# A change to a kernel

A Trainium2 kernel in raw Bass. Each change is traced through the code before it is run; then its result is given, and at the end why.

## The inputs

From the reference program:

~~~python
kernel_name = 'mk_lm_tower_d2_tok_ids256_r4_230e69'
~~~

The reference program's inputs, by name, type and shape:

~~~text
x: int32 [2, 1024]
L0_tok_W: float32 [50257, 64]
L0_attn_Wq: float32 [64, 64]
L0_attn_Wkv: float32 [128, 64]
L0_attn_Wproj: float32 [64, 64]
L0_attn_bproj: float32 [64]
L0_ffn_ln1_w: float32 [64]
L0_ffn_ln2_w: float32 [64]
L0_ffn_wq: float32 [64, 64]
L0_ffn_wk: float32 [32, 64]
L0_ffn_wv: float32 [32, 64]
L0_ffn_wo: float32 [64, 64]
L0_ffn_router_w: float32 [8, 64]
L0_ffn_w1: float32 [8, 170, 64]
L0_ffn_w2: float32 [8, 64, 170]
L0_ffn_w3: float32 [8, 170, 64]
L1_attn_u_w: float32 [192, 64]
L1_attn_u_b: float32 [192]
L1_attn_v_w: float32 [192, 64]
L1_attn_v_b: float32 [192]
L1_attn_o_w: float32 [64, 192]
L1_attn_o_b: float32 [64]
L1_attn_t_w: float32 [64, 64]
L1_attn_t_b: float32 [64]
L1_attn_pos_w: float32 [8, 1]
L1_attn_pos_b: float32 [8]
L1_attn_rpe_lw: float32 [3, 8, 8]
L1_attn_rpe_lb: float32 [3, 8]
L1_attn_out_w: float32 [192, 8]
L1_attn_out_b: float32 [192]
L1_ffn_weight: float32 [64, 64]
L1_ffn_bias: float32 [64]
~~~

## The kernel

This version passes the check below. Parts that the changes do not touch are left out, as marked.

~~~python
from contextlib import ExitStack
import numpy as np
import concourse.bass as bass
from concourse import mybir
F32 = mybir.dt.float32
F32R = mybir.dt.float32r
BF16 = mybir.dt.bfloat16
I32 = mybir.dt.int32
ALU = mybir.AluOpType
ACT = mybir.ActivationFunctionType
AXX = mybir.AxisListType.X
P = 128
B, N, C = 2, 1024, 64
NT = N // P
H1 = 8
NH, NKV, HD = 4, 2, 16
NE, HID = 8, 170
NPAIR = NE // 2
# ... lines 19 to 22 left out
L = N // 2
NB = N // L
NW = 3
STREAMS = 3
V_TILES = (0, 2, 1, 3, 4, 6, 5, 7)
STREAM_WINDOW = (1, 2, 0)
NU = L // 2 // P
NM = L // P
NK = L // P
CONSTANTS = {n: i + 1 for i, n in enumerate(("geo_zero", "geo_ones", "va1_ones", "va2_zero", "va2_ones", "wst_zero",
                                             "wpc_zero"))}
NORMS = {"var1": 1, "var2": 2, "msq2": 3, "var2b": 4, "var3": 5, "var3b": 6, "var4": 7,
         "std1": 1, "std2": 2, "rms2": 3, "rms2b": 4, "std3": 5, "rms3b": 6, "std4": 7}
EARLY_AF = 5
GR = R + 1
NEG = -1.0e30
NTERM = 6
Q_SLOTS = ((1, 4, 1), (4, 6, 1), (0, 1, 1))
K_SLOTS = ((0, 5, 2), (1, 6, 4), (3, 4, 1))
# ... lines 42 to 47 stand in the diff
LAG = 4
GSLOTS = LAG + 1
ALL_PAIRS = 4 * NPAIR
SUMMED = ALL_PAIRS - 2
DUOS = {(n, n3): None for n in range(ALL_PAIRS) for n3 in range(3)}
DUOS[4, 1], DUOS[5, 1] = 0, 1
for _d in range(2, ALL_PAIRS // 2 - 1):
    DUOS[2 * _d + 2, 1] = _d
DUOS[ALL_PAIRS - 1, 2] = ALL_PAIRS // 2 - 1
TOP_UNITS = [(0, 0, (0, 1, 2, 3)), (0, 1, (0, 1)), (0, 1, (2, 3)), (1, 1, (0, 1)), (1, 1, (2, 3)), (1, 0, (0, 1, 2, 3))]
def row_items(c, heads):
    items = []
    if c == 1:
        items += [(i, (hh,), 0, 512, 0) for i in range(4) for hh in heads]
# ... lines 62 to 66 left out
ROW_ITEMS = [row_items(c, heads) for _, c, heads in TOP_UNITS]
# ... lines 68 to 107 left out
WCOLS = {}
_at = 0
for _n, _w in (("q1", P), ("kv1", 2 * P), ("proj1", P), ("q2", P), ("q2r", P), ("k2", 64), ("k2r", 64), ("v2", 64),
               ("wo2", P), ("v3", 2 * D1), ("u3", 2 * D1), ("o3", 3 * P), ("t3", P), ("w4", P),
               ("bproj", P), ("ub", 2 * D1), ("vb", 2 * D1), ("ob", 1), ("tb", P), ("b4", P), ("ln2", P),
# ... lines 113 to 116 left out
RCOLS = {}
# ... lines 118 to 129 left out
NSPLIT = ECOLS["rt"][1]
def spread(v, dim, n):
    v = v.unsqueeze(dim)
    shape = list(v.shape)
    shape[dim] = n
    return v.broadcast_to(shape)
def build(nc, idx, emb, pe, wpack, rpack, epack, ident, bfc, rope, tm, tu, tk, out):
    with ExitStack() as ctx:
# ... lines 138 to 141 left out
        ps = ctx.enter_context(nc.psum_tensor("ps", [P, 8, 512], F32))
# ... lines 143 to 152 left out
        xc = sb("xc", [P, NT, B, C])
        sq = sb("sq", [P, NT, B, C])
        x1 = sb("x1", [P, NT, B, C])
        xT = sb("xT", [P, N])
        st = sb("st", [P, 12, NT * B])
        rw = sb("rw", [P, 8, NT * B * NE])
        def W(name, lo=0, hi=None):
            a, b = WCOLS[name]
            return w[:, a + lo:(b if hi is None else a + hi)]
# ... lines 162 to 164 left out
        def E(name, lo=0, hi=None):
# ... lines 166 to 175 left out
        def plan(region, *parts):
            at, views = 0, []
# ... lines 178 to 199 left out
        us, vs, osp, prd = plan(arena, ([NT, 384], F32), ([NT, 384], F32), ([NB * NK, 2, 384], F32), ([4, 2, 384], F32))
        _, yT3 = plan(arena, ([NT, 384], F32), ([NT, 3, P], F32))
# ... lines 202 to 205 left out
        tmp = sb("tmp", [P, N])
# ... lines 207 to 212 left out
        halves = sb("halves", [P, 8])
# ... lines 214 to 223 left out
        veo, vsum, y3, ssum = plan(share, ([2, NB, NU, 384], F32), ([2, NU, 384], F32), ([2, 384], F32), ([2, 2, 384], F32))
# ... lines 225 to 230 left out
        def S(name):
            if name not in names:
                names[name] = sem(name)
            return names[name]
        def mm(o, l, r, start=True, stop=True, **kw):
            return nc.tensor.matmul(o, l, r, start=start, stop=stop, **kw)
        block = ctx.enter_context(nc.Block())
        @block.sync
        def _(sp):
# ... lines 240 to 248 left out
            at = 3 * P + B * NPAIR * P
            for b in range(B):
                sp.dma_start(kst[MROW:KROWS, b * NKV:b * NKV + NKV].rearrange("p g t -> p (g t)").rearrange("p (n t) -> p n t", t=P),
                             spread(bfc[0:65:32, at:at + P], 1, NKV * N // P)).then_inc(ld_ones, 16)
            for a, (lo, hi) in enumerate(SLICES):
                sp.wait_ge(gathered[a], 16 * B * (hi - lo))
# ... lines 255 to 262 left out
            def stack_q(b, c, hh, done):
                at = 16 * (b * NH + hh)
                sp.dma_start(qst[0:MROW, c, b * NH + hh],
                             pieces_q[c][at:at + 16].rearrange("p n t -> p (n t)")).then_inc(S("stacks%d" % done), 16)
            def stack_k(b, c, g, done):
                at = 64 * c + 16 * (b * NKV + g)
                sp.dma_start(kst[0:MROW, b * NKV + g, c * 512:(c + 1) * 512],
                             pieces_k[at:at + 16].rearrange("p n t -> p (n t)")).then_inc(S("stacks%d" % done), 16)
# ... lines 271 to 299 left out
            for a in range(2):
                sp.wait_ge(S("final%d" % a), 1)
                sp.dma_start(out[:, a * 512:(a + 1) * 512],
                             sq[:, 4 * a:4 * a + 4].rearrange("p j b c -> p (j b c)")).then_inc(S("stored"), 16)
            sp.wait_ge(S("stored"), 32)
        @block.gpsimd
        def _(pool):
            def step(ins):
                chain[0] += 1
                ins.then_inc(pool_chain, 1)
                pool.wait_ge(pool_chain, chain[0])
# ... lines 311 to 322 left out
            nc.gpsimd.memset(halves[:], 0.5).then_inc(S("halves"), 1)
# ... lines 324 to 328 left out
            for a, (lo, hi) in enumerate(SLICES):
                pool.wait_ge(gathered[a], 16 * B * (hi - lo))
            pool.wait_ge(S("constants"), CONSTANTS["va2_ones"])
            def duplicate(n):
                pcs, (first, end, by), value = ((pieces_q0, Q_SLOTS[0], 1), (pieces_k, K_SLOTS[0], 2), (pieces_q1, Q_SLOTS[0], 5))[n]
                pool.wait_ge(S("rounded"), value)
                nc.gpsimd.tensor_copy(pcs[:, first + by:end:by], spread(pcs[:, first], 1, 2)).then_inc(S("copies"), 1)
            def split_low(lo, hi):
                nc.gpsimd.tensor_tensor(e_lo[:, lo:hi], e_raw[:, lo:hi], e_hi[:, lo:hi].bitcast(F32), ALU.subtract).then_inc(S("e_low"), 1)
# ... lines 338 to 352 left out
            pool.wait_ge(S("af_done"), 2 * NK + 2)
            split_low(LOW_CUTS[2], NSPLIT)
            def late_constants():
# ... lines 356 to 359 left out
                bias = W("ub", 0, 4 * D1).rearrange("p (x b c) -> p x b c", x=2, b=B)[0:96, :, 0]
                left = xc[0:96].rearrange("p j b c -> p (j b c)")[:, 0:2 * D1].rearrange("p (x c) -> p x c", x=2)
                pool.wait_ge(S("constants"), CONSTANTS["wpc_zero"])
                step(nc.gpsimd.tensor_copy(uvb[:], bias))
                step(nc.gpsimd.tensor_tensor(left, bias, uvb[:], ALU.subtract))
                step(nc.gpsimd.tensor_copy(uvb[32:64], left[32:64]))
                step(nc.gpsimd.tensor_copy(uvb[64:96], left[64:96]))
                step(nc.gpsimd.tensor_tensor(left[64:96], left[64:96], uvb[64:96], ALU.subtract))
                nc.gpsimd.tensor_copy(uvb[64:96], left[64:96]).then_inc(S("bias_pieces"), 1)
                pool.wait_ge(S("bias_pieces"), 1)
            def top_pieces(m):
# ... lines 371 to 380 left out
                step(nc.gpsimd.tensor_tensor(x, x, pcs[:, 0], ALU.subtract))
                step(nc.gpsimd.tensor_copy(pcs[:, 1], x))
                nc.gpsimd.tensor_tensor(pcs[:, 2], x, pcs[:, 1], ALU.subtract).then_inc(S("top_pieces"), 1)
# ... lines 384 to 414 left out
            for n in range(STREAMS * NK):
                kt, x = n // STREAMS, n % STREAMS
                pool.wait_ge(S("prd"), 2 * (n + 1))
                if x < 2:
                    dst = osp[:, (1 - x) * NK + kt]
                else:
                    dst = ssum[:, kt % 2]
                    if kt >= 2:
                        pool.wait_ge(S("spectra0"), kt - 1)
                        pool.wait_ge(S("spectra1"), kt - 1)
                p1, p2 = prd[:, 2 * (n % 2)], prd[:, 2 * (n % 2) + 1]
                nc.gpsimd.tensor_tensor(dst[:, 0], p1[:, 0], p1[:, 1], ALU.subtract).then_inc(S("part"), 1)
                nc.gpsimd.tensor_tensor(dst[:, 1], p2[:, 0], p2[:, 1], ALU.add).then_inc(S("part"), 1)
                if x == 2:
# ... lines 429 to 441 stand in the diff
        @block.tensor
        def _(pe):
            def transposes(src, banks, ready, done, values=(1, 2)):
                for j in range(NT):
                    if j % 4 == 0:
                        pe.wait_ge(ready, values[j // 4])
                    ins = nc.tensor.transpose(ps[:, banks + j // 4, (j % 4) * P:(j % 4 + 1) * P],
                                              src[:, j].rearrange("p b c -> p (b c)"), idt[:])
                    if j % 4 == 3:
                        ins.then_inc(done, 1)
            def projection(x, weights, banks, done):
                for j in range(NT):
                    if j % 4 == 0:
                        pe.wait_ge(S(x + ("_lo", "_hi")[j // 4]), 1)
                    ins = mm(ps[:, banks + j // 4, (j % 4) * P:(j % 4 + 1) * P], xT[:, j * P:(j + 1) * P], W(weights))
                    if j % 4 == 3:
                        ins.then_inc(done, 1)
            def keep_warm(n, bank):
                for _ in range(n):
                    mm(ps[:, bank], ident_b, bfc_s[:, 0:512])
            pe.wait_ge(ld_rp, 16)
            pe.wait_ge(ld_id, 16)
            for i in range(LAYERS + 1):
                pe.wait_ge(S("r_sq"), i + 1)
                mm(ps[:, 0, 0:2 * P], RP("ones"), rh[:, 1]).then_inc(S("r_ss"), 1)
                if i < LAYERS:
                    pe.wait_ge(S("r_act"), i + 1)
                    mm(ps[:, 1, 0:2 * P], RP("l%d" % i), rh[:, 3]).then_inc(S("r_lin"), 1)
                if i == LAYERS - 1:
                    pe.wait_ge(ld_bf, 16)
                    keep_warm(2, 7)
            transposes(sq, 2, S("n1"), S("T1"))
            pe.wait_ge(ld_w, 16)
            for c in range(2):
                pe.wait_ge(S(("xT1_lo", "xT1_hi")[c]), 1)
                mm(ps[:, 4 + c], W("q1"), xT[:, c * 512:(c + 1) * 512]).then_inc(S("q1"), 1)
            KVB = (0, 1, 2, 3)
            for j in range(NT):
                mm(ps[:, KVB[j // 2], (j % 2) * 256:(j % 2 + 1) * 256], xT[:, j * P:(j + 1) * P], W("kv1")).then_inc(S("kv1"), 1)
            keep_warm(6, 6)
# ... lines 482 to 485 left out
            for j in range(NT):
# ... lines 487 to 489 left out
                ins = mm(ps[:, 6, 0:P + 1], kf1[:, j].rearrange("p b c -> p (b c)"), va1[:, j, 0:P + 1],
# ... lines 491 to 494 left out
            for j in range(NT):
                ins = mm(ps[:, j // 2, (j % 2) * 256:(j % 2) * 256 + 144], qf1[:, j * P:(j + 1) * P], cbd[:])
                if j % 4 == 3:
                    ins.then_inc(S("nd1"), 1)
            keep_warm(4, 6)
            transposes(sq, 4, S("attn1"), S("T1b"))
# ... lines 501 to 503 left out
            for s in range(2):
                for q in range(NM):
                    ins = mm(ps[32 * q:32 * q + 32, 4 + s], geo[:, s, q, :], tm_s[:, s, q, :], tile_position=(0, 32 * q))
                ins.then_inc(S("gf"), 1)
            for q in range(NM):
                a = RCOLS["alt"][0] + 2 * q
                ins = mm(ps[32 * q:32 * q + 32, 6, 0:2], geo[:, 0, q, :], rp[:, a:a + 2], tile_position=(0, 32 * q))
# ... lines 511 to 523 left out
            def queries(c, banks):
                pe.wait_ge(S(("xT2_lo", "xT2_hi")[c]), 1)
                for x, name in enumerate(("q2", "q2r")):
                    mm(ps[:, banks + x], W(name), xT[:, c * 512:(c + 1) * 512]).then_inc(S("qk2"), 1)
# ... lines 528 to 561 left out
            def score_rows(m, n):
                b, c, _ = TOP_UNITS[m]
                i, heads, key0, wd, part = ROW_ITEMS[m][n]
# ... lines 565 to 574 left out
            def top_transpose(m):
# ... lines 576 to 578 left out
                mm(ps[0:n, bank, 0:P], mpc[:, m % 2, 0:n], ident_b).then_inc(S("ring"), 1)
            def score_cols(n):
                k, j = COL_STEPS[n]
                b, c, hp = COL_UNITS[k]
                if n == 0:
                    pe.wait_ge(S("af_done"), 2 * NK + 1)
# ... lines 585 to 687 left out
            def spread_weights(n):
# ... lines 689 to 694 left out
                mm(ps[:, 7], selw(b, pr), wst[:, hf * 512:(hf + 1) * 512]).then_inc(S("wbp"), 1)
# ... lines 696 to 741 left out
            for n, (t, pr) in enumerate(order):
# ... lines 743 to 749 left out
                if n == LAG - 1:
                    pe.wait_ge(S("wpc"), 3)
                    for j in range(NT):
                        ins = mm(ps[0:96, 6 + j // 4, (j % 4) * P:(j % 4 + 1) * P], wpc[:, j].rearrange("p q e -> p (q e)"), ident_b)
                    ins.then_inc(S("wT"), 1)
            last_experts_out()
            keep_warm(22, 6)
            transposes(x1, 2, S("n3"), S("T3"))
            def uv(n):
                tile = V_TILES[n] if n < NT else n - NT
                at = (tile // 4) * L + (1 - tile // 2 % 2) * (L // 2) + tile % 2 * P
                bank = 4 + 2 * (n % 2) if n < NT else 6
                for b in range(B):
                    mm(ps[:, bank + b, 0:D1], xT[64 * b:64 * b + 64, at:at + P],
                       W(("v3", "u3")[n // NT], b * D1, (b + 1) * D1)[64 * b:64 * b + 64],
                       start=True, stop=False, tile_position=(64 * b, 0), skip_group_check=True)
                for b in range(B):
                    ins = mm(ps[:, bank + b, 0:D1], one_rows, uvb[:, 1 - n // NT], start=False, stop=True, skip_group_check=True)
                ins.then_inc(S("uv"), 1)
            pe.wait_ge(S("bias_pieces"), 1)
            for n in range(NT):
                if n >= 2:
                    pe.wait_ge(S("uv_silu"), n - 1)
# ... lines 773 to 775 left out
            pe.wait_ge(S("uv_silu"), NT)
            uv(NT)
            pe.wait_ge(ld_u, 32)
            for n in range(STREAMS * NK):
                kt, x = n // STREAMS, n % STREAMS
# ... lines 781 to 784 left out
                for s in range(2):
                    for u in range(NU):
                        ins = mm(ps[:, 2 * (n % 3) + s, 0:384], tu_s[:, s, u, kt * P:(kt + 1) * P],
                                 vsum[:, s, u] if x == 2 else veo[:, s, x, u], start=(u == 0), stop=(u == NU - 1))
                ins.then_inc(S("spec"), 1)
                if 1 <= n < NT:
                    pe.wait_ge(S("uv_silu"), NT + n)
                    uv(NT + n)
            pe.wait_ge(ld_k, 32)
            def back_transposes(unit):
                if unit == 0:
                    pe.wait_ge(S("prd"), 2 * STREAMS * NK)
                for k in range(2):
                    n = 2 * unit + k
                    pe.wait_ge(S("y3"), n + 1)
                    if n >= 2:
                        pe.wait_ge(S("yT3"), n - 1)
                    for c in range(3):
                        ins = nc.tensor.transpose(ps[:, 4 + n % 2, c * P:(c + 1) * P],
                                                  y3[:, n % 2, c * P:(c + 1) * P], idt[:])
                    ins.then_inc(S("yTp"), 1)
            def output_projection(blk, k):
# ... lines 807 to 817 stand in the diff
            def last_projection(a):
                pe.wait_ge(S("h_centred"), a + 1)
                for j in range(4):
                    ins = nc.tensor.transpose(ps[:, 2 + a, j * P:(j + 1) * P], xc[:, 4 * a + j].rearrange("p b c -> p (b c)"), idt[:])
                ins.then_inc(S("T4"), 1)
                pe.wait_ge(S("xT4"), a + 1)
                for j in range(4 * a, 4 * a + 4):
                    ins = mm(ps[:, 4 + a, (j % 4) * P:(j % 4 + 1) * P], xT[:, j * P:(j + 1) * P], W("w4"))
                ins.then_inc(S("o4"), 1)
            for unit in range(NB * NU):
                blk, u = unit // NU, unit % NU
                if unit < 2:
                    pe.wait_ge(S("prd"), 2 * (STREAMS * NK - 2 + unit))
                else:
                    pe.wait_ge(S("inv_read"), unit - 1)
                for kt in range(NK):
                    pe.wait_ge(S("spectra%d" % blk), kt + 1)
# ... lines 835 to 854 stand in the diff
            chain = [0]
            def step(ins):
                chain[0] += 1
                ins.then_inc(act_chain, 1)
                act.wait_ge(act_chain, chain[0])
            def evac(bank, done_wait, value, out_sem, scale=None):
                act.wait_ge(done_wait, value)
                if scale is None:
                    nc.scalar.copy(xT[:, 0:512], ps[:, bank]).then_inc(out_sem, 1)
                else:
                    nc.scalar.activation(xT[:, 0:512], ps[:, bank], ACT.Copy, scale=scale).then_inc(out_sem, 1)
            def squares(i, src):
                for a in range(2):
                    act.wait_ge(S("centred"), 2 * (i - 1 - (i > 2)) + a + 1)
                    nc.scalar.activation(sq[:, 4 * a:4 * a + 4], src[:, 4 * a:4 * a + 4], ACT.Square).then_inc(S("squared"), 1)
            loads = [0]
            def next_function(func):
                nc.scalar.activation(unused[:, loads[0]:loads[0] + 1], idt[0:1, 0:1], func)
                loads[0] += 1
            act.wait_ge(ld_id, 16)
            next_function(ACT.Sqrt)
            def first_squares(a):
                lo, hi = SLICES[a]
                act.wait_ge(S("first_centred"), a + 1)
                nc.scalar.activation(sq[:, lo:hi], xc[:, lo:hi], ACT.Square).then_inc(S("first_squared"), 1)
            act.wait_ge(ld_rp, 16)
            nc.scalar.activation(rh[:, 0], RP("lag"), ACT.Identity, scale=RP("pw"), bias=RP("pb")).then_inc(S("r_h"), 1)
            for i in range(LAYERS):
# ... lines 883 to 885 left out
                nc.scalar.activation(rh[:, 2], ps[:, 0, 0:2 * P], ACT.Sqrt, scale=1.0 / R).then_inc(S("r_rms"), 1)
# ... lines 887 to 894 left out
            nc.scalar.activation(st[:, 3], st[:, 2], ACT.Sqrt).then_inc(S("roots"), 1)
            act.wait_ge(S("r_ss"), LAYERS + 1)
            nc.scalar.activation(rh[:, 2], ps[:, 0, 0:2 * P], ACT.Sqrt, scale=1.0 / R).then_inc(S("r_rms"), 1)
            evac(2, S("T1"), 1, S("xT1_lo"))
            next_function(ACT.Exp)
            act.wait_ge(S("qmin"), 1)
            nc.scalar.activation(qf1[:], tmp[:], ACT.Exp).then_inc(S("qexp"), 1)
# ... lines 902 to 904 left out
            for a in range(2):
                act.wait_ge(S("kf1"), a + 1)
                nc.scalar.copy(va1[:, 4 * a:4 * a + 4, 0:P].rearrange("p j (b c) -> p j b c", b=B),
                               ps[:, 2 * a:2 * a + 2].rearrange("p a (g b k c) -> p (a g) b k c", g=2, b=B, k=2)[:, :, :, 1, :]).then_inc(S("va1"), 1)
            next_function(ACT.Sqrt)
            evac(4, S("T1b"), 1, S("xT1b_lo"))
            def squares_of(i, a):
                act.wait_ge(S("centred"), 2 * (i - 1 - (i > 2)) + a + 1)
                nc.scalar.activation(sq[:, 4 * a:4 * a + 4], xc[:, 4 * a:4 * a + 4], ACT.Square).then_inc(S("squared"), 1)
            squares_of(1, 0)
            for s in range(2):
                act.wait_ge(S("gf"), s + 1)
                nc.scalar.copy(gt[:, s], ps[:, 4 + s]).then_inc(S("gt_done"), 1)
            nc.scalar.copy(gt2[:, 1:P], ps[:, 4, 1:P]).then_inc(S("gt_done"), 1)
            act.wait_ge(S("gf"), 3)
            nc.scalar.copy(gt2[:, 0:1], ps[:, 6, 0:1]).then_inc(S("gt_done"), 1)
# ... lines 921 to 926 left out
            for n in range(EARLY_AF):
                af_copy(n, (2, 6, 4)[n % 3])
                if n == 0:
                    act.wait_ge(S("mean_squares"), NORMS["var2"])
                    nc.scalar.activation(st[:, 3], st[:, 2], ACT.Sqrt).then_inc(S("roots"), 1)
                if n == 1:
                    act.wait_ge(S("mean_squares"), NORMS["msq2"])
                    nc.scalar.activation(st[:, 6], st[:, 5], ACT.Sqrt).then_inc(S("roots"), 1)
            evac(2, S("T2"), 1, S("xT2_lo"), scale=W("ln1"))
            def piece(n, value, pcs, slots, part, src):
                first, end, by = slots[part]
                act.wait_ge(S(("rotated", "rest")[part]), value)
                dst = pcs[:, first:end:by] if part else pcs[:, first]
                nc.scalar.copy(dst, spread(src, 1, 2) if part else src).then_inc(S("rounded"), 1)
# ... lines 941 to 959 left out
            nc.scalar.copy(afx[:, 0], af[:, 0, 0]).then_inc(S("af_done"), 1)
            def y_copy(k):
# ... lines 962 to 965 left out
                nc.scalar.copy(yT[:, k % 4], ps[:, 7]).then_inc(S("yT"), 1)
# ... lines 967 to 983 left out
            next_function(ACT.Sqrt)
            for a in (1, 0):
                act.wait_ge(S("ring_read"), RING_ORDER.index(("o", a, 0)) + 1)
                nc.scalar.activation(sq[:, 4 * a:4 * a + 4], x1[:, 4 * a:4 * a + 4], ACT.Square).then_inc(S("squared"), 1)
            act.wait_ge(S("mean_squares"), NORMS["var2b"])
            nc.scalar.activation(st[:, 3], st[:, 2], ACT.Sqrt).then_inc(S("roots"), 1)
            next_function(ACT.Exp)
            for b in range(B):
                act.wait_ge(S("Te"), b + 1)
                nc.scalar.copy(xs[:, b, 0:512], ps[:, (0, 4)[b]]).then_inc(S("xs_lo"), 1)
            act.wait_ge(S("lmax"), 1)
            nc.scalar.activation(rw[:, 1], rw[:, 0], ACT.Exp).then_inc(S("lexp"), 1)
            next_function(ACT.Silu)
            for n in range(ALL_PAIRS):
                for n3 in range(3):
# ... lines 999 to 1002 left out
                    nc.scalar.activation(sil[:, m % 2], ps[:, m % 2], ACT.Silu).then_inc(S("silu"), 1)
                    if DUOS[n, n3] is not None:
                        for d in (2 * DUOS[n, n3], 2 * DUOS[n, n3] + 1):
# ... lines 1006 to 1008 left out
                            nc.scalar.copy(wb[:, d % 2], ps[:, 7]).then_inc(S("wb"), 1)
                if n == LAG - 1:
                    act.wait_ge(S("wT"), 1)
                    act.wait_ge(S("constants"), CONSTANTS["wst_zero"])
                    nc.scalar.copy(wst[0:96], ps[0:96, 6:8].rearrange("p a t -> p (a t)")).then_inc(S("wst"), 1)
            next_function(ACT.Sqrt)
            squares(3, xc)
            act.wait_ge(S("mean_squares"), NORMS["var3"])
            nc.scalar.activation(st[:, 3], st[:, 2], ACT.Sqrt).then_inc(S("roots"), 1)
            next_function(ACT.Silu)
            act.wait_ge(S("T3"), 1)
            nc.scalar.copy(xT[:, 0:L // 2], ps[:, 2, 0:L // 2][:, ::-1]).then_inc(S("xT3_lo"), 1)
            nc.scalar.copy(xT[:, L // 2:L], ps[:, 2, L // 2:L]).then_inc(S("xT3_lo"), 1)
            def y_columns(n):
                act.wait_ge(S("yTp"), n + 1)
                src = ps[:, 4 + n % 2, 0:384].rearrange("p (c t) -> p c t", c=3)
                nc.scalar.copy(yT3[:, n], src).then_inc(S("yT3"), 1)
            for n in range(2 * NT):
                act.wait_ge(S("uv"), n + 1)
                bank = 4 + 2 * (n % 2) if n < NT else 6
# ... lines 1029 to 1060 stand in the diff
            chain = [0]
            def step(ins):
                chain[0] += 1
                ins.then_inc(dve_chain, 1)
                dve.wait_ge(dve_chain, chain[0])
            def evac(bank, done_wait, value, out_sem, scale=None):
                dve.wait_ge(done_wait, value)
                if scale is None:
                    V.tensor_copy(xT[:, 512:N], ps[:, bank]).then_inc(out_sem, 1)
                else:
                    V.tensor_scalar(xT[:, 512:N], ps[:, bank], scale, None, ALU.mult).then_inc(out_sem, 1)
            def per_token(v):
                return spread(v, 2, C)
            def flat3(t):
# ... lines 1075 to 1077 left out
            def half3(t, a):
                return t[:, 4 * a:4 * a + 4].rearrange("p j b c -> p (j b) c")
# ... lines 1080 to 1083 left out
            def hst(k, a):
                return st[:, k, 8 * a:8 * a + 8]
            def square_sums(i, halves=(0, 1)):
                for n, a in enumerate(halves):
                    dve.wait_ge(S("squared"), 2 * (i - 1) + n + 1)
                    step(V.tensor_reduce(hst(1, a), half3(sq, a), AXX, ALU.add))
            def centre(i, var_sem, complete=None):
                for a in range(2):
                    if complete:
                        complete(a)
                    step(V.tensor_reduce(hst(0, a), half3(h, a), AXX, ALU.add))
                    V.scalar_tensor_tensor(out=half3(xc, a), in0=spread(hst(0, a), 2, C), scalar=-1.0 / C, in1=half3(h, a),
                                           op0=ALU.mult, op1=ALU.add).then_inc(S("centred"), 1)
                square_sums(i)
                V.tensor_scalar(st[:, 2], st[:, 1], 1.0 / C, 1e-5, ALU.mult, ALU.add).then_inc(var_sem, 1)
            def scale_rows(dst, src, k, done):
                for a in range(2):
                    V.tensor_tensor(half3(dst, a), half3(src, a), spread(hst(k, a), 2, C), ALU.mult).then_inc(done, 1)
# ... lines 1102 to 1106 left out
            def weigh(n):
# ... lines 1108 to 1111 left out
                V.tensor_tensor(zp_[:, n % 2], ps[:, 5 + n % 2], wb[:, n % 2], ALU.mult).then_inc(S("zpair"), 1)
            dve.wait_ge(ld_rp, 16)
            def square(i):
# ... lines 1115 to 1117 left out
                V.tensor_tensor(rh[:, 1], rh[:, 0], rh[:, 0], ALU.mult).then_inc(S("r_sq"), 1)
            def normalise(i):
# ... lines 1120 to 1122 left out
                V.scalar_tensor_tensor(out=rh[:, 3], in0=rh[:, 0], scalar=0.0, in1=rh[:, 2], op0=ALU.max,
                                       op1=ALU.mult).then_inc(S("r_act"), 1)
            def embed(a):
                lo, hi = SLICES[a]
                dve.wait_ge(gathered[a], 16 * B * (hi - lo))
                rows = lambda t: t[:, lo:hi].rearrange("p j b c -> p (j b) c")
# ... lines 1129 to 1131 left out
                V.scalar_tensor_tensor(out=rows(xc), in0=spread(total, 2, C), scalar=-1.0 / C, in1=rows(h),
                                       op0=ALU.mult, op1=ALU.add).then_inc(S("first_centred"), 1)
            def first_sums(a):
                lo, hi = SLICES[a]
# ... lines 1136 to 1150 left out
            V.tensor_scalar(st[:, 2], st[:, 1], 1.0 / C, 1e-5, ALU.mult, ALU.add).then_inc(S("mean_squares"), 1)
# ... lines 1152 to 1163 left out
            V.tensor_scalar(tmp[:], qps, 0.0, None, ALU.min).then_inc(S("qmin"), 1)
# ... lines 1165 to 1172 left out
            for a in range(2):
                g = slice(8 * a, 8 * a + 8)
                if a == 1:
                    V.scalar_tensor_tensor(out=rh[:, 3], in0=rh[:, 0], scalar=0.0, in1=rh[:, 2], op0=ALU.max,
                                           op1=ALU.mult).then_inc(S("r_act"), 1)
# ... lines 1178 to 1187 left out
            for d in range(NW):
# ... lines 1189 to 1191 left out
                V.tensor_tensor(geo[:, 1, :, d * GR:d * GR + R], plus, minus, ALU.subtract).then_inc(S("geo_done"), 1)
            dve.wait_ge(S("ctx1"), 1)
            dve.wait_ge(ld_w, 16)
            V.tensor_tensor(cbd[:, 0:P], ps[:, 6, 0:P], W("mask_c"), ALU.mult).then_inc(S("cbd"), 1)
            V.tensor_scalar(cbd[:, P:144], W("mask_k"), ps[:, 6, P:P + 1], None, ALU.mult).then_inc(S("cbd"), 1)
            nd = ps[:, 0:4].rearrange("p a (g x) -> p (a g) x", g=2)
            den = rw[:, 0].rearrange("p (j g) -> p j g", g=16)
            for a in range(2):
# ... lines 1200 to 1203 left out
                V.tensor_tensor(sq[:, js].rearrange("p j b (g d) -> p j (b g) d", d=8),
                                nd[:, js, 0:P].rearrange("p j (g d) -> p j g d", d=8),
                                spread(den[:, js], 3, 8), ALU.mult).then_inc(S("attn1"), 1)
# ... lines 1207 to 1214 left out
            V.tensor_scalar(st[:, 5], st[:, 5], 1.0 / C, 1e-6, ALU.mult, ALU.add).then_inc(S("mean_squares"), 1)
# ... lines 1216 to 1219 left out
            def split_experts(part):
                dve.wait_ge(ld_e, 32)
                at = slice(part * E_PART, min(NSPLIT, (part + 1) * E_PART))
                V.tensor_copy(e_hi[:, at], e_raw[:, at]).then_inc(S("e_high"), 1)
# ... lines 1224 to 1227 left out
            def turn(n, banks, dst, rest, tables):
                dve.wait_ge(S("qk2"), 2 * n + 1)
                V.tensor_tensor(dst, ps[:, banks], tables[0], ALU.mult).then_inc(S("rope_read"), 1)
                dve.wait_ge(S("qk2"), 2 * n + 2)
                V.tensor_tensor(rest, ps[:, banks + 1], tables[1], ALU.mult).then_inc(S("rope_read"), 1)
                dve.wait_ge(S("rope_read"), 2 * n + 2)
                V.tensor_tensor(dst, dst, rest, ALU.add).then_inc(S("rotated"), 1)
            def rest_of(value, x, pcs, slots, rest):
                dve.wait_ge(S("rounded"), value)
                V.tensor_tensor(rest, x, pcs[:, slots[0][0]], ALU.subtract).then_inc(S("rest"), 1)
            def last_piece(value, pcs, slots, rest, done):
                dve.wait_ge(S("rounded"), value)
                V.tensor_tensor(pcs[:, slots[2][0]], rest, pcs[:, slots[1][0]], ALU.subtract).then_inc(done, 1)
# ... lines 1241 to 1251 left out
            def reduce_rows(n, m, item):
                i, heads, _, wd, part = ROW_ITEMS[m][item]
                at = heads[0] - TOP_UNITS[m][2][0]
                src = ps[:, RING_BANKS[n % 3], 0:len(heads) * wd].rearrange("p (h t) -> p h t", t=wd)
                V.tensor_reduce(top_view(m, part)[:, at:at + len(heads), i], src, AXX, ALU.max, negate=True).then_inc(S("ring_read"), 1)
            def divide(n, b, c):
                y = ps[:, RING_BANKS[n % 3]].rearrange("p (j h d) -> p j h d", j=4, h=NH)
                at = 16 * (2 * b + c)
# ... lines 1260 to 1262 left out
                V.tensor_tensor(sq[:, 4 * c:4 * c + 4, b, :].rearrange("p j (h d) -> p j h d", d=HD), y[:, :, :, 0:HD],
                                spread(dn, 3, HD), ALU.mult).then_inc(S("ring_read"), 1)
            for n, (kind, x, y) in enumerate(RING_ORDER):
# ... lines 1266 to 1283 left out
                elif kind == "yT":
                    V.tensor_copy(xT[:, x * 512:(x + 1) * 512], ps[:, bank]).then_inc(S("ring_read"), 1)
# ... lines 1286 to 1288 left out
            V.tensor_scalar(st[:, 2], st[:, 1], 1.0 / C, 1e-6, ALU.mult, ALU.add).then_inc(S("mean_squares"), 1)
            dve.wait_ge(S("roots"), NORMS["rms2b"])
            step(V.reciprocal(st[:, 4], st[:, 3]))
            for a in range(2):
                step(V.tensor_tensor(half3(xc, a), half3(x1, a), spread(hst(4, a), 2, C), ALU.mult))
                step(V.tensor_tensor(halfj(xc, a), halfj(xc, a), spread(W("ln2"), 1, 4), ALU.mult))
                hi, lo = (fhl[:, 4 * a:4 * a + 4, :, q, :].rearrange("p j b c -> p (j b) c") for q in range(2))
                V.tensor_copy(hi.bitcast(F32R), half3(xc, a)).then_inc(S("fhl"), 1)
                dve.wait_ge(S("fhl"), 2 * a + 1)
                V.tensor_tensor(lo, half3(xc, a), hi, ALU.subtract).then_inc(S("fhl"), 1)
            for b in range(B):
                dve.wait_ge(S("Te"), 3 + b)
                V.tensor_copy(xs[:, b, 512:N], ps[:, (1, 5)[b]]).then_inc(S("xs_hi"), 1)
# ... lines 1302 to 1308 left out
            V.tensor_tensor(g3(0), lg, each(st[:, 5]), ALU.subtract).then_inc(S("lmax"), 1)
            gates = [0]
            def gate():
# ... lines 1312 to 1317 left out
                V.tensor_tensor(gh[:, n % GSLOTS, n3], ps[:, 2 + m % 3], sil[:, m % 2], ALU.mult).then_inc(S("gated"), 1)
# ... lines 1319 to 1323 left out
            for k in range(2):
                probs = g3(2 + k)
                step(V.tensor_reduce(st[:, 7 + k], probs, AXX, ALU.max))
                step(V.tensor_tensor(g3(4), probs, each(st[:, 7 + k]), ALU.is_equal))
                gate()
                step(V.scalar_tensor_tensor(out=g3(4), in0=g3(4), scalar=-TOPK_OFF, in1=eidx, op0=ALU.mult, op1=ALU.add))
                step(V.tensor_reduce(st[:, 9], g3(4), AXX, ALU.min))
                gate()
                step(V.tensor_tensor(g3(5 + k), enum, each(st[:, 9]), ALU.is_equal))
                if k == 0:
                    step(V.scalar_tensor_tensor(out=g3(3), in0=g3(5), scalar=-2.0, in1=g3(2), op0=ALU.mult, op1=ALU.add))
                    gate()
            step(V.tensor_tensor(st[:, 7], st[:, 7], st[:, 8], ALU.add))
            step(V.tensor_scalar(st[:, 7], st[:, 7], 1e-9, None, ALU.add))
            gate()
            step(V.reciprocal(st[:, 7], st[:, 7]))
            step(V.tensor_tensor(g3(5), g3(5), g3(6), ALU.add))
            gate()
            step(V.tensor_tensor(g3(5), g3(5), g3(2), ALU.mult))
            step(V.tensor_tensor(g3(7), g3(5), each(st[:, 7]), ALU.mult))
# ... lines 1344 to 1349 left out
            step(V.tensor_tensor(r16, w16, pieces_w[0], ALU.subtract))
# ... lines 1351 to 1353 left out
            V.tensor_tensor(pieces_w[2], r16, pieces_w[1], ALU.subtract).then_inc(S("wpc"), 1)
# ... lines 1355 to 1363 left out
            step(V.reciprocal(st[:, 4], st[:, 3]))
            scale_rows(x1, xc, 4, S("n3"))
            dve.wait_ge(S("T3"), 2)
            V.tensor_copy(xT[:, L:L + L // 2], ps[:, 3, 0:L // 2][:, ::-1]).then_inc(S("xT3_hi"), 1)
            V.tensor_copy(xT[:, L + L // 2:N], ps[:, 3, L // 2:L]).then_inc(S("xT3_hi"), 1)
            for i in range(NB):
                for u in range(NU):
                    dve.wait_ge(S("uv_silu"), 4 * i + 2 * u + 2)
                    a, b = vs[:, 4 * i + u], vs[:, 4 * i + NU + u]
                    V.tensor_tensor(veo[:, 0, i, u], a, b, ALU.add).then_inc(S("folded"), 1)
                    V.tensor_tensor(veo[:, 1, i, u], a, b, ALU.subtract).then_inc(S("folded"), 1)
            dve.wait_ge(S("folded"), 4 * NB)
            for s in range(2):
                V.tensor_tensor(vsum[:, s], veo[:, s, 0], veo[:, s, 1], ALU.add).then_inc(S("folded"), 1)
            def spectra(kt):
                dve.wait_ge(S("part"), 2 * STREAMS * (kt + 1))
                V.tensor_tensor(osp[:, kt], osp[:, kt], ssum[:, kt % 2], ALU.add).then_inc(S("spectra0"), 1)
            dve.wait_ge(S("af_done"), 2 * NK + 2)
            for n in range(STREAMS * NK):
                kt, x = n // STREAMS, n % STREAMS
                d = STREAM_WINDOW[x]
                dve.wait_ge(S("spec"), n + 1)
                pcs = ps[:, 2 * (n % 3):2 * (n % 3) + 2, 0:384].rearrange("p s (b c) -> p s b c", b=B)
                if n >= 2:
                    dve.wait_ge(S("part"), 2 * (n - 1))
                own, cross = (prd[:, 2 * (n % 2) + y].rearrange("p s (b c) -> p s b c", b=B) for y in range(2))
                sc = (afx[:] if kt == 0 else af[:, kt])[:, :, d]
                V.tensor_tensor(own, pcs, spread(af[:, kt, ::-1, d], 2, B), ALU.mult).then_inc(S("prd"), 1)
                V.tensor_tensor(cross, pcs, spread(sc, 2, B), ALU.mult).then_inc(S("prd"), 1)
                if x == 0 and kt >= 1:
                    spectra(kt - 1)
# ... lines 1395 to 1420 stand in the diff
                                ALU.add).then_inc(S("t3_sum"), 1)
            def branch_squares(a):
                dve.wait_ge(S("t3_squared"), a + 1)
                V.tensor_reduce(hst(1, a), half3(sq, a), AXX, ALU.add).then_inc(S("t3_mean"), 1)
            def branch_scale(a):
                dve.wait_ge(S("t3_root"), a + 1)
                step(V.tensor_scalar(hst(3, a), hst(3, a), float(D1) ** -0.5, 1e-8, ALU.mult, ALU.add))
                step(V.reciprocal(hst(4, a), hst(3, a)))
                V.tensor_tensor(half3(xc, a), half3(xc, a), spread(hst(4, a), 2, C), ALU.mult).then_inc(S("t3_scaled"), 1)
# ... lines 1430 to 1465 stand in the diff
            V.tensor_tensor(half2(sq, 1), half2(xc, 1), half2(x1, 1), ALU.add).then_inc(S("final1"), 1)
def positions():
    pos = np.arange(N, dtype=np.float32)[:, None]
    d = np.arange(C)
    inv = np.power(np.float32(10000.0), -((d - d % 2).astype(np.float32) / np.float32(C))).astype(np.float32)
    ang = (pos * inv).astype(np.float32).astype(np.float64)
    pe = np.where(d % 2 == 0, np.sin(ang), np.cos(ang)).astype(np.float32)
    return np.ascontiguousarray(pe.reshape(NT, P, C).transpose(1, 0, 2))
def rope_tables():
    inv = (1.0 / 10000.0 ** (np.arange(0, HD, 2, dtype=np.float32) / HD)).astype(np.float32)
    f = np.outer(np.arange(N, dtype=np.float32), inv).astype(np.float32)
    emb = np.concatenate([f, f], -1)
    sign = np.where(np.arange(HD) < HD // 2, -1.0, 1.0).astype(np.float32)
    t = np.stack([np.tile(np.cos(emb).T, (P // HD, 1)), np.tile((np.sin(emb) * sign).T, (P // HD, 1))], 1)
    return np.ascontiguousarray(t.astype(np.float32))
def fourier_tables():
# ... lines 1482 to 1494 left out
    return (lay(tm, NM), lay(tu, NU), lay(tk, NK),
            alt.reshape(NM, P, 2).transpose(1, 0, 2).reshape(P, -1).astype(np.float32))
def kernel(**inputs):
# ... lines 1498 to 1509 left out
    turned = lambda m: m.reshape(-1, HD, C)[:, rot].reshape(-1, C)
    wp = np.zeros((P, WTOT), f32)
    def put(name, m):
        lo, hi = WCOLS[name]
        wp[:m.shape[0], lo:hi] = m.reshape(m.shape[0], -1)
# ... lines 1515 to 1526 left out
    o3 = twice(a["L1_attn_o_w"].T).reshape(3, P, P).transpose(1, 0, 2)
    put("o3", o3.reshape(P, -1))
# ... lines 1529 to 1533 left out
    put("ob", np.tile(a["L1_attn_o_b"], 2)[:, None])
# ... lines 1535 to 1545 left out
    def rput(name, m):
        lo, hi = RCOLS[name]
# ... lines 1548 to 1612 left out
~~~

## The check

Each version is built for the chip and then run in the instruction-level simulator with its race detector on. The run must end, and the outputs must be finite and agree with the reference within bounds. A version can fail by a data race, a semaphore race, a deadlock, NaN or inf, wrong values, a read of memory that it has not written, or a refusal by the build. The simulator fills memory that was never written with NaN and refuses most reads of bytes that still belong to an earlier tile.

## Change 1, to the kernel above

~~~diff
--- before.py
+++ after.py
@@ -42,6 +42,7 @@
 MROW = HD * NTERM
 KROWS = MROW + 3
 TOPK_OFF = float(NE)
+O3_BANKS = ((6, 6), (7, 6))
 SLICES = ((0, 4), (4, 6), (6, 8))
 E_PART = 1027
 LOW_CUTS = (1048, 1560, 2584)
@@ -429,13 +430,18 @@
                     pool.wait_ge(S("part"), 2 * (n + 1))
                     nc.gpsimd.tensor_tensor(osp[:, NK + kt], osp[:, NK + kt], dst, ALU.add).then_inc(S("spectra1"), 1)
             pool.wait_ge(S("halves"), 1)
-            for a in range(2):
-                pool.wait_ge(S("t3_mean"), a + 1)
-                nc.gpsimd.tensor_tensor(st[:, 3, 8 * a:8 * a + 8], st[:, 1, 8 * a:8 * a + 8], halves[:], ALU.pow).then_inc(S("t3_root"), 1)
+            pool.wait_ge(S("t3_mean"), 1)
+            nc.gpsimd.tensor_tensor(st[:, 3, 0:8], st[:, 1, 0:8], halves[:], ALU.pow).then_inc(S("t3_root"), 1)
             rows = lambda t, a: t[:, 4 * a:4 * a + 4].rearrange("p j b c -> p j (b c)")
-            for a in range(2):
-                pool.wait_ge(S("h_new"), a + 1)
+            def biased(a):
                 nc.gpsimd.tensor_tensor(rows(x1, a), rows(h, a), spread(W("b4"), 1, 4), ALU.add).then_inc(S("h_biased"), 1)
+            pool.wait_ge(S("h_new"), 1)
+            pool.wait_ge(S("t3_sum"), 2)
+            biased(0)
+            pool.wait_ge(S("h_var"), 1)
+            nc.gpsimd.tensor_tensor(st[:, 3, 0:8], st[:, 2, 0:8], halves[:], ALU.pow).then_inc(S("h_root"), 1)
+            pool.wait_ge(S("h_centred"), 2)
+            biased(1)
             pool.wait_ge(S("w4_scaled"), 1)
             pool.wait_ge(S("h_biased"), 1)
             nc.gpsimd.tensor_tensor(rows(sq, 0), rows(xc, 0), rows(x1, 0), ALU.add).then_inc(S("final0"), 1)
@@ -807,11 +813,11 @@
                 n = 4 * blk + 2 * k
                 pe.wait_ge(S("yT3"), n + 2)
                 for c in range(3):
-                    ins = mm(ps[:, 6 + blk, 2 * k * P:2 * k * P + 2 * P], W("o3", c * P, (c + 1) * P), yT3[:, n:n + 2, c, :],
+                    ins = mm(ps[:, O3_BANKS[blk][k], 2 * k * P:2 * k * P + 2 * P], W("o3", c * P, (c + 1) * P), yT3[:, n:n + 2, c, :],
                              start=(c == 0), stop=(c == 2))
                 ins.then_inc(S("o3"), 1)
             def residual_projection(a):
-                pe.wait_ge(S("d3"), 2 * (a + 1))
+                pe.wait_ge(S("d3"), 4 * (a + 1))
                 for j in range(4):
                     ins = mm(ps[:, a, j * P:(j + 1) * P], tmp[:, (4 * a + j) * P:(4 * a + j + 1) * P], W("t3"))
                 ins.then_inc(S("t3"), 1)
@@ -835,20 +841,21 @@
                     for s in range(2):
                         ins = mm(ps[:, 2 * (unit % 2) + s, 0:384], tk_s[:, s, kt, u * P:(u + 1) * P],
                                  osp[:, blk * NK + kt, s], start=(kt == 0), stop=(kt == NK - 1))
+                    if unit and kt == (NK - 2 if unit < 3 else 0):
+                        back_transposes(unit - 1)
+                    if unit == 3 and kt == 1:
+                        residual_projection(0)
                 ins.then_inc(S("inv"), 1)
-                if unit >= 1:
-                    back_transposes(unit - 1)
-            pe.wait_ge(S("uv_silu"), 2 * NT)
-            output_projection(0, 0)
-            output_projection(0, 1)
+                if unit == 2:
+                    pe.wait_ge(S("uv_silu"), 2 * NT)
+                    output_projection(0, 0)
+                    output_projection(0, 1)
+            output_projection(1, 0)
             back_transposes(NB * NU - 1)
-            output_projection(1, 0)
-            residual_projection(0)
             output_projection(1, 1)
             residual_projection(1)
-            keep_warm(24, 7)
             last_projection(0)
-            keep_warm(4, 7)
+            keep_warm(10, 7)
             last_projection(1)
         @block.scalar
         def _(act):
@@ -1029,32 +1036,42 @@
                 dst = vs[:, V_TILES[n]] if n < NT else us[:, n - NT]
                 nc.scalar.activation(dst.rearrange("p (b c) -> p b c", b=B), ps[:, bank:bank + 2, 0:D1],
                                      ACT.Silu).then_inc(S("uv_silu"), 1)
+            part = lambda t, a: t[:, 4 * a:4 * a + 4]
+            def branch_square(a):
+                act.wait_ge(S("t3_sum"), a + 1)
+                nc.scalar.activation(part(sq, a), part(xc, a), ACT.Square).then_inc(S("t3_squared"), 1)
+            def branch_silu(a):
+                act.wait_ge(S("t3_scaled"), a + 1)
+                nc.scalar.activation(part(xc, a), part(xc, a), ACT.Silu).then_inc(S("t3_silu"), 1)
+            def last_square(a):
+                act.wait_ge(S("h_centred"), a + 1)
+                nc.scalar.activation(part(sq, a), part(xc, a), ACT.Square).then_inc(S("h_squared"), 1)
             for unit in range(NB * NU):
+                if unit >= 1:
+                    y_columns(2 * unit - 2)
+                    y_columns(2 * unit - 1)
+                if unit == 3:
+                    branch_square(0)
                 act.wait_ge(S("inv"), unit + 1)
                 if unit >= 1:
                     act.wait_ge(S("inv_read"), unit)
-                nc.scalar.copy(tmp[:, 0:384], ps[:, 2 * (unit % 2), 0:384]).then_inc(S("inv_even"), 1)
-                for k in range(2):
-                    if unit >= 1:
-                        y_columns(2 * (unit - 1) + k)
-            for n in range(2 * NB * NU - 2, 2 * NB * NU):
-                y_columns(n)
-            part = lambda t, a: t[:, 4 * a:4 * a + 4]
-            for a in range(2):
-                act.wait_ge(S("t3_sum"), a + 1)
-                nc.scalar.activation(part(sq, a), part(xc, a), ACT.Square).then_inc(S("t3_squared"), 1)
-            for a in range(2):
-                act.wait_ge(S("t3_scaled"), a + 1)
-                nc.scalar.activation(part(xc, a), part(xc, a), ACT.Silu).then_inc(S("t3_silu"), 1)
+                nc.scalar.copy(tmp[:, 512:896], ps[:, 2 * (unit % 2), 0:384]).then_inc(S("inv_even"), 1)
+            y_columns(2 * NB * NU - 2)
+            y_columns(2 * NB * NU - 1)
+            branch_silu(0)
             next_function(ACT.Sqrt)
-            for a in range(2):
-                act.wait_ge(S("h_centred"), a + 1)
-                nc.scalar.activation(part(sq, a), part(xc, a), ACT.Square).then_inc(S("h_squared"), 1)
-                act.wait_ge(S("T4"), a + 1)
-                nc.scalar.copy(xT[:, 512 * a:512 * a + 512], ps[:, 2 + a]).then_inc(S("xT4"), 1)
-            for a in range(2):
-                act.wait_ge(S("h_var"), a + 1)
-                nc.scalar.activation(st[:, 3, 8 * a:8 * a + 8], st[:, 2, 8 * a:8 * a + 8], ACT.Sqrt).then_inc(S("h_std"), 1)
+            last_square(0)
+            branch_square(1)
+            act.wait_ge(S("t3_mean"), 2)
+            nc.scalar.activation(st[:, 3, 8:16], st[:, 1, 8:16], ACT.Sqrt).then_inc(S("t3_root"), 1)
+            next_function(ACT.Silu)
+            branch_silu(1)
+            next_function(ACT.Sqrt)
+            last_square(1)
+            act.wait_ge(S("T4"), 2)
+            nc.scalar.copy(xT[:, 512:N], ps[:, 3]).then_inc(S("xT4"), 1)
+            act.wait_ge(S("h_var"), 2)
+            nc.scalar.activation(st[:, 3, 8:16], st[:, 2, 8:16], ACT.Sqrt).then_inc(S("h_std"), 1)
         @block.vector
         def _(dve):
             V = nc.vector
@@ -1395,26 +1412,26 @@
             spectra(NK - 1)
             step(V.tensor_tensor(flat2(h), flat2(h), flat2(x1), ALU.add))
             dve.wait_ge(S("uv_silu"), 2 * NT)
-            for unit in range(NB * NU):
+            def inverse_rows(unit):
                 dve.wait_ge(S("inv_even"), unit + 1)
                 odd = ps[:, 1 + 2 * (unit % 2), 0:384]
                 if unit >= 1:
                     dve.wait_ge(S("yTp"), 2 * unit)
-                step(V.tensor_tensor(y3[:, 0], tmp[:, 0:384], odd, ALU.add))
-                V.tensor_tensor(y3[:, 1], tmp[:, 0:384], odd, ALU.subtract).then_inc(S("inv_read"), 1)
+                at = 4 * (unit // NU) + unit % NU
+                step(V.tensor_tensor(y3[:, 0], tmp[:, 512:896], odd, ALU.add))
+                V.tensor_tensor(y3[:, 0], y3[:, 0], us[:, at], ALU.mult).then_inc(S("y3"), 1)
+                V.tensor_tensor(y3[:, 1], tmp[:, 512:896], odd, ALU.subtract).then_inc(S("inv_read"), 1)
                 dve.wait_ge(S("inv_read"), unit + 1)
-                at = 4 * (unit // NU) + unit % NU
-                V.tensor_tensor(y3[:, 0], y3[:, 0], us[:, at], ALU.mult).then_inc(S("y3"), 1)
                 V.tensor_tensor(y3[:, 1], y3[:, 1], us[:, at + NU], ALU.mult).then_inc(S("y3"), 1)
-            def residual(a):
+            def residual(a, u):
                 lo, mid, hi = 512 * a, 512 * a + 2 * P, 512 * a + 4 * P
-                tiles = lambda v: v.rearrange("p (k t) -> p k t", t=P)
-                o3 = tiles(ps[:, 6 + a])
-                dve.wait_ge(S("o3"), 2 * (a + 1))
-                V.scalar_tensor_tensor(out=tiles(tmp[:, lo:mid][:, ::-1]), in0=tiles(xT[:, lo:mid]), scalar=W("ob"),
-                                       in1=o3[:, 1::2], op0=ALU.subtract, op1=ALU.subtract).then_inc(S("d3"), 1)
-                V.scalar_tensor_tensor(out=tiles(tmp[:, mid:hi]), in0=tiles(xT[:, mid:hi]), scalar=W("ob"),
-                                       in1=o3[:, 0::2], op0=ALU.subtract, op1=ALU.subtract).then_inc(S("d3"), 1)
+                at = slice(u * P, (u + 1) * P)
+                o3 = ps[:, O3_BANKS[a][u]].rearrange("p (k t) -> p k t", t=P)
+                dve.wait_ge(S("o3"), max(2, 2 * a + u + 1))
+                V.scalar_tensor_tensor(out=tmp[:, lo:mid][:, ::-1][:, at], in0=xT[:, lo:mid][:, at], scalar=W("ob"),
+                                       in1=o3[:, 2 * u + 1], op0=ALU.subtract, op1=ALU.subtract).then_inc(S("d3"), 1)
+                V.scalar_tensor_tensor(out=tmp[:, mid:hi][:, at], in0=xT[:, mid:hi][:, at], scalar=W("ob"),
+                                       in1=o3[:, 2 * u], op0=ALU.subtract, op1=ALU.subtract).then_inc(S("d3"), 1)
             def branch_sum(a):
                 dve.wait_ge(S("t3"), a + 1)
                 V.tensor_tensor(halfj(xc, a), ps[:, a].rearrange("p (j x) -> p j x", j=4), spread(W("tb"), 1, 4),
@@ -1430,36 +1447,46 @@
             def add_branch(a):
                 dve.wait_ge(S("t3_silu"), a + 1)
                 V.tensor_tensor(half2(h, a), half2(h, a), half2(xc, a), ALU.add).then_inc(S("h_new"), 1)
-            def centre_last(a):
-                dve.wait_ge(S("h_new"), a + 1)
-                step(V.tensor_reduce(hst(0, a), half3(h, a), AXX, ALU.add))
-                V.scalar_tensor_tensor(out=half3(xc, a), in0=spread(hst(0, a), 2, C), scalar=-1.0 / C, in1=half3(h, a),
-                                       op0=ALU.mult, op1=ALU.add).then_inc(S("h_centred"), 1)
             def last_variance(a):
                 dve.wait_ge(S("h_squared"), a + 1)
                 step(V.tensor_reduce(hst(1, a), half3(sq, a), AXX, ALU.add))
                 V.tensor_scalar(hst(2, a), hst(1, a), 1.0 / C, 1e-5, ALU.mult, ALU.add).then_inc(S("h_var"), 1)
             def last_scale(a):
-                dve.wait_ge(S("h_std"), a + 1)
+                dve.wait_ge(S(("h_root", "h_std")[a]), 1)
                 step(V.reciprocal(hst(4, a), hst(3, a)))
                 dve.wait_ge(S("o4"), a + 1)
                 V.tensor_tensor(half3(xc, a), ps[:, 4 + a].rearrange("p (g c) -> p g c", c=C), spread(hst(4, a), 2, C),
                                 ALU.mult).then_inc(S("w4_scaled"), 1)
-            residual(0)
+            def centre_sum(a):
+                dve.wait_ge(S("h_new"), a + 1)
+                step(V.tensor_reduce(hst(0, a), half3(h, a), AXX, ALU.add))
+            def centre_last(a):
+                V.scalar_tensor_tensor(out=half3(xc, a), in0=spread(hst(0, a), 2, C), scalar=-1.0 / C, in1=half3(h, a),
+                                       op0=ALU.mult, op1=ALU.add).then_inc(S("h_centred"), 1)
+            for unit in range(3):
+                inverse_rows(unit)
+            residual(0, 0)
+            residual(0, 1)
             branch_sum(0)
-            residual(1)
             branch_squares(0)
+            inverse_rows(3)
+            branch_scale(0)
+            residual(1, 0)
+            add_branch(0)
+            residual(1, 1)
+            centre_sum(0)
+            centre_last(0)
             branch_sum(1)
+            dve.wait_ge(S("T4"), 1)
+            V.tensor_copy(xT[:, 0:512], ps[:, 2]).then_inc(S("xT4"), 1)
             branch_squares(1)
-            branch_scale(0)
-            add_branch(0)
             branch_scale(1)
-            centre_last(0)
+            last_variance(0)
             add_branch(1)
+            centre_sum(1)
             centre_last(1)
-            last_variance(0)
+            last_scale(0)
             last_variance(1)
-            last_scale(0)
             last_scale(1)
             dve.wait_ge(S("w4_scaled"), 2)
             dve.wait_ge(S("h_biased"), 2)
~~~

### Trace

1. Hunks in order.
- `O3_BANKS = ((6, 6), (7, 6))`.
- Pool: `t3_root` for half 0 only; `biased(a)`; new pow into `st[:, 3, 0:8]` on `h_root`; waits on `t3_sum`, `h_var`, `h_centred`.
- PE `output_projection`: bank from `O3_BANKS`; `residual_projection` waits `d3 >= 4*(a+1)`.
- PE inverse loop: `back_transposes` and `residual_projection(0)` (bank 0) move inside the `kt` loop; `keep_warm` on bank 7 changes.
- ACT: staging moves to `tmp[:, 512:896]`; `y_columns` come first; Sqrt into `st[:, 3, 8:16]` on `t3_root`; the half-0 `xT4` copy leaves.
- DVE: `inverse_rows`, `residual(a, u)` (`tmp`, `xT`, `d3`), a copy of bank 2 on `xT4`, new order.

2. Counts: NU=2, NK=4, units 0..3. `d3` gains 2 per `residual`, so 4 and 8 match the PE waits. `o3` counts 1,2,3,4; waits are 2,2,3,4. Both agree.

3. Deadlock? PE unit 0 waits `spectra0`. Unit 1 at kt=2 runs `back_transposes(0)`: `prd` 24, `y3` 1 and 2 from `inverse_rows(0)`, needing only `inv` 1. Unit 2 waits `inv_read` 1; `back_transposes(1)` needs `y3` 3,4 and `yT3` 1,2; ACT gives those at the top of its unit 1, needing `yTp` 1,2. After unit 2, `yT3` 2 and 4 come from ACT unit 2's top. Unit 3: `back_transposes(2)` needs `y3` 5,6 from `inverse_rows(2)`, needing `inv` 3. `residual_projection(0)` needs `d3` 4, which DVE gives after `o3` 2. ACT unit 3: `y_columns(4,5)`, `branch_square(0)` on `t3_sum` 1, then `inv` 4. DVE `branch_squares(0)`, then `inverse_rows(3)` on `inv_even` 4. No cycle so far.

4. Tail. `branch_scale(0)` takes `t3_root` 1 from Pool. `branch_silu(0)` follows `y_columns(6,7)`, which need `back_transposes(3)`, which needs `y3` 8, given earlier. `residual(1,1)` needs `o3` 4, after `yT3` 8. `branch_sum(1)` needs `t3` 2, after `d3` 8. `T4` 1 needs `h_centred` 1. ACT `last_square(0)`, `branch_square(1)`, `t3_mean` 2 from `branch_squares(1)`, `t3_root` 2, `branch_silu(1)` all resolve. Pool waits `h_var` 1, `h_centred` 2, `w4_scaled` 1, each given by DVE without Pool beyond `h_root` 1. The run ends.

5. Two-writer semaphores. `t3_root`: ACT's increment follows `t3_mean` 2, after `branch_scale(0)` already waited for 1 on DVE; value 1 can only be Pool's. `xT4`: ACT's copy waits `T4` 2, which PE gives after `pe.wait_ge(S("xT4"), 1)` in `last_projection(0)`. Each wait has one possible source.

6. Bank 0 inside unit 3. Unit 3 accumulates in banks 2 and 3; `residual_projection(0)` writes bank 0, last used by unit 2. ACT's read gives `inv_even` 3, waited by `inverse_rows(2)` before `residual(0,·)` gives `d3` 4. The transposes use banks 4 and 5, so the open groups keep their written-bits. `residual_projection(1)` writes bank 1, read by `inverse_rows(2)`: the subtract carries `inv_read` 3 and DVE waits for it before `d3`. Closed.

7. Banks 6 and 7. `output_projection(0,0/1)` write bank 6 columns 0:256 and 256:512; DVE starts only at `o3` 2. The second group's start clears bits, not data, as the Trainium skill's PSUM — Partial Sum Buffer states, and the first group is finished. (1,0) writes bank 7 columns 0:256, read as `o3[:, 0:2]`; (1,1) writes bank 6 columns 256:512, read as `o3[:, 2:4]`. Earlier bank 6 reads carry `d3` 1..4, and PE waited `d3` 4 in unit 3. `keep_warm(10, 7)` follows the wait `d3` 8. Indices: old `o3[:, 1::2][u]` is tile 2u+1, and `[::-1][:, at]` is tile u of the old view. Same values.

8. `tmp`. Staging 512:896 is apart from `residual(0)`'s 0:512. ACT's copy for unit 3 waits `inv_read` 3. `residual(1,0)` writes 640:896 after `inverse_rows(3)`, whose last `tmp` read carries `inv_read` 4, waited on DVE. PE reads 0:512 at `d3` 4 and 512:1024 at `d3` 8. Ordered.

9. `y3`. `inverse_rows(unit)` waits `yTp >= 2*unit` before rewriting both slots. The add is a `step`, so the multiply on `y3[:, 0]` follows completion; the slot-1 multiply follows `inv_read`. Fine.

10. Banks 2, 4, 5 late. `last_projection(0)` transposes into bank 2, read by ACT with `inv_even` 4, which DVE waited before `h_centred` 1. Bank 3: read under `inv_read` 4. The w4 matmuls into banks 4, 5 follow `yT3` 8. DVE's new copy reads bank 2 at `T4` 1 and writes `xT[:, 0:512]`, last read by `residual(0,·)`: does DVE know those are complete? `branch_sum(0)` waited `t3` 1, which PE gave after `d3` 4. ACT's write of `xT[:, 512:N]` follows `T4` 2, after `d3` 8 on PE. Both close.

11. `st`. Pool's second pow writes `st[:, 3, 0:8]` after `h_var` 1; `branch_scale(0)`'s accesses were steps. `last_variance(0)` rewrites `hst(1, 0)`, read by Pool under `t3_root` 1, which DVE waited. ACT reads `st[:, 1, 8:16]` under `t3_root` 2, waited before `last_variance(1)`. `halves` is 0.5 with shape [P, 8]; all operands are SBUF, legal for GpSimd. `last_scale(1)` rewrites `hst(4, 1)` after `t3_silu` 2.

12. `sq` and `xc`. `last_square(0)` rewrites `sq` half 0 read under `t3_mean` 1: chain `t3_mean` 1, Pool `t3_root` 1, `t3_scaled` 1, waited by ACT. `branch_sum(0)` now writes `xc` half 0 earlier; its previous readers are ACT `squares(3, xc)`, waited through `squared`, and `scale_rows`, whose `n3` PE waited before `T3`, which DVE waited. `centre_last(0)` writes `xc` after `h_new` 1. `last_scale(0)` writes `xc` half 0 after `h_root` (behind `h_squared` 1) and `o4` 1 (behind `T4` 1). Pool's final write to `sq` half 0 follows `w4_scaled` 1, after `last_variance(0)`'s step.

13. `x1`, `h`. `biased(0)` reads `h` half 0 after `h_new` 1 and writes `x1`, last read by the `step` add before the inverse rows and by the `T3` transposes. `biased(1)` waits `h_centred` 2, which follows `centre_sum(1)`'s wait on `h_new` 2. `h_biased` has one incrementing engine; the wait for 1 after two issued increments stood in the old order as well, and GpSimd queues are per-core FIFO, so increment 1 is `biased(0)`.

14. `yT3` shares `arena` after `us`, over `vs` (8×384 floats, exactly). `y_columns(0)` waits `yTp` 1, behind `prd` 24 and so behind `folded`; `osp` is untouched. The definition of `plan` is partly left out. Banks 4/5 in `back_transposes(0)` are guarded by `prd` 24; unit 1's banks 2/3 by `prd` 22.

15. Weighing. No cycle, no ambiguous wait, no unordered access found, and indices match the old mapping. The riskiest new access is `output_projection(1, 1)` rewriting bank 6, closed by `pe.wait_ge(S("d3"), 4 * (a + 1))` in unit 3; next the staging in `tmp[:, 512:896]`, closed by `dve.wait_ge(S("inv_read"), unit + 1)`. The version is forecast to pass.

Verdict before the run: it passes the check (chance of passing: 80 in 100).

### Result

The version passed the check.

## Why change 1 passed

A near version failed with a data race:

~~~text
PsumBankConflict: PSUM bank conflict (core 0): DVE READ(ps) and the earlier PE WRITE(ps) both use PSUM bank 6, partitions 0-31, and nothing orders them: the earlier instruction is PE instruction #1115 and engine DVE is only synchronized with PE instructions through #1112.
Prior Instruction I-2080 :  PE Matmult out=[dt.float32@ps_set+3328:[[4096, 128], [1, 256]]] in=[dt.float32@arena_set+4096:[[16384, 128], [384, 2], [1, 128]], dt.float32@w_set+2112:[[4178, 128], [1, 128]]] start_tensor_calc=False stop_tensor_calc=True tile_size=(128, 128) tile_position=(0, 0)  update:S[o3]++1
[cut]
~~~

From that version to this one:

~~~diff
--- before.py
+++ after.py
@@ -43,4 +43,5 @@
 KROWS = MROW + 3
 TOPK_OFF = float(NE)
+O3_BANKS = ((6, 6), (7, 6))
 SLICES = ((0, 4), (4, 6), (6, 8))
 E_PART = 1027
@@ -813,5 +814,5 @@
                 pe.wait_ge(S("yT3"), n + 2)
                 for c in range(3):
-                    ins = mm(ps[:, 6 + blk, 2 * k * P:2 * k * P + 2 * P], W("o3", c * P, (c + 1) * P), yT3[:, n:n + 2, c, :],
+                    ins = mm(ps[:, O3_BANKS[blk][k], 2 * k * P:2 * k * P + 2 * P], W("o3", c * P, (c + 1) * P), yT3[:, n:n + 2, c, :],
                              start=(c == 0), stop=(c == 2))
                 ins.then_inc(S("o3"), 1)
@@ -1426,6 +1427,6 @@
                 lo, mid, hi = 512 * a, 512 * a + 2 * P, 512 * a + 4 * P
                 at = slice(u * P, (u + 1) * P)
-                o3 = ps[:, 6 + a].rearrange("p (k t) -> p k t", t=P)
-                dve.wait_ge(S("o3"), 2 * a + u + 1)
+                o3 = ps[:, O3_BANKS[a][u]].rearrange("p (k t) -> p k t", t=P)
+                dve.wait_ge(S("o3"), max(2, 2 * a + u + 1))
                 V.scalar_tensor_tensor(out=tmp[:, lo:mid][:, ::-1][:, at], in0=xT[:, lo:mid][:, at], scalar=W("ob"),
                                        in1=o3[:, 2 * u + 1], op0=ALU.subtract, op1=ALU.subtract).then_inc(S("d3"), 1)
~~~

The weak place is the output projection's PSUM banks, since `residual` now reads half a bank at a time. The rule comes from the Trainium skill, PSUM — Partial Sum Buffer: two engines on one bank and quadrant collide even at disjoint columns. The message agrees with it.

The near version waited `2 * a + u + 1`, so `residual(0, 0)` read bank 6 at `o3` 1. I-2080 writes `ps_set+3328` (6×512+256) from `arena_set+4096` (3072+2×384+256) and increments `o3`, which makes it the last matmul of `output_projection(0, 1)`. DVE was ordered only through #1112, three instructions before #1115. The unnamed read is likely `residual(0, 0)`.

`dve.wait_ge(S("o3"), max(2, 2 * a + u + 1))` holds that read until both groups finish. The original kernel was protected by `dve.wait_ge(S("o3"), 2 * (a + 1))`.

With `6 + blk`, `residual(1, 0)` at `o3` 3 could likewise meet `output_projection(1, 1)` in bank 7 (not run). `O3_BANKS` moves that group to bank 6, whose readers PE awaited at `d3` 4 in unit 3. The simulator pass settles nothing about the chip.

The trace in hindsight. Step 7 decided it: "DVE starts only at `o3` 2" is the wait whose absence failed the near version, though step 15 ranked `output_projection(1, 1)` as riskier.

Step 3 has two false statements. "`yT3` 2 and 4 come from ACT unit 2's top": `yT3` 2 comes from `y_columns(1)` at unit 1's top, and unit 2's top gives 3 and 4. "needing only `inv` 1": DVE also waits `uv_silu` 16 before `inverse_rows(0)`.

Steps 12 (the `squared` wait for `xc`) and 14 (`plan`) rested on left-out lines; that `prd` lies behind `folded` is printed, since `dve.wait_ge(S("folded"), 4 * NB)` stands before the loop that gives `prd`. The pass settles these for the simulator, and `arena_set+4096` confirms step 14's placement of `yT3`.

To carry over. When a PSUM read is split to start on part of a bank, check that its wait covers every matmul group that may still write that bank and quadrant, not only the group behind the columns read.
